# A change to a kernel

A Trainium2 kernel in raw Bass for eight cores. Each change is traced through the code before it is run; then its result is given, and at the end why.

## The inputs

From the reference program:

~~~python
kernel_name = 'mk_seq_postln_d1_jaxref_1024_83fb88'
def setup_inputs(seed: int = 0):
    np.random.seed(seed)
    _w = jnp.asarray
    def _L0_attn_setup():
        import jax, jax.numpy as jnp
        import numpy as np
        D_MODEL = 1024
        NUM_HEADS = 16
        HEAD_DIM = D_MODEL // NUM_HEADS
        key = jax.random.key(seed)
        ks = jax.random.split(key, 7)
        B, T, C = (4, 2048, D_MODEL)
        s = 1.0 / np.sqrt(C)
        return {'x': jax.random.normal(ks[0], (B, T, C), dtype=jnp.float32), 'ln_gamma': jnp.ones((C,), dtype=jnp.float32), 'ln_beta': jnp.zeros((C,), dtype=jnp.float32), 'w_qkv': jax.random.normal(ks[1], (C, 3 * C), dtype=jnp.float32) * s, 'b_qkv': jnp.zeros((3 * C,), dtype=jnp.float32), 'w_out': jax.random.normal(ks[2], (C, C), dtype=jnp.float32) * s, 'b_out': jnp.zeros((C,), dtype=jnp.float32)}
    _L0_attn_in = _L0_attn_setup()
    def _L0_ffn_setup():
        import jax, jax.numpy as jnp
        import numpy as np
        D_MODEL = 1024
        M = 64
        INNER = 16
        key = jax.random.key(seed)
        ks = jax.random.split(key, 9)
        def init(k, shape, fan_in):
            bound = 1.0 / np.sqrt(fan_in)
            return jax.random.uniform(k, shape, jnp.float32, -bound, bound)
        x = jax.random.normal(ks[0], (16, 4096, D_MODEL), dtype=jnp.float32)
        Win = init(ks[1], (D_MODEL, M), D_MODEL)
        bin_ = init(ks[2], (M,), D_MODEL)
        W1 = init(ks[3], (M, INNER), 1)
        b1 = init(ks[4], (M, INNER), 1)
        W2 = init(ks[5], (M, INNER), INNER)
        b2 = init(ks[6], (M,), INNER)
        Wout = init(ks[7], (M, D_MODEL), M)
        bout = init(ks[8], (D_MODEL,), M)
        return {'x': x, 'Win': Win, 'bin_': bin_, 'W1': W1, 'b1': b1, 'W2': W2, 'b2': b2, 'Wout': Wout, 'bout': bout}
    _L0_ffn_in = _L0_ffn_setup()
    _d = {
        "L0_attn_x": _L0_attn_in["x"],
        "L0_attn_ln_gamma": _L0_attn_in["ln_gamma"],
        "L0_attn_ln_beta": _L0_attn_in["ln_beta"],
        "L0_attn_w_qkv": _L0_attn_in["w_qkv"],
        "L0_attn_b_qkv": _L0_attn_in["b_qkv"],
        "L0_attn_w_out": _L0_attn_in["w_out"],
        "L0_attn_b_out": _L0_attn_in["b_out"],
        "L0_ffn_Win": _L0_ffn_in["Win"],
        "L0_ffn_bin_": _L0_ffn_in["bin_"],
        "L0_ffn_W1": _L0_ffn_in["W1"],
        "L0_ffn_b1": _L0_ffn_in["b1"],
        "L0_ffn_W2": _L0_ffn_in["W2"],
        "L0_ffn_b2": _L0_ffn_in["b2"],
        "L0_ffn_Wout": _L0_ffn_in["Wout"],
        "L0_ffn_bout": _L0_ffn_in["bout"],
    }
    _x0 = _d["L0_attn_x"]
    _d["L0_attn_x"] = jax.random.normal(jax.random.fold_in(jax.random.key(seed), 1), (4, 4096, 1024), dtype=_x0.dtype)
    del _x0
    return _d
~~~

## The kernel

This version passes the check below. Parts that the changes do not touch are left out, as marked.

~~~python
from contextlib import ExitStack
import numpy as np
import ml_dtypes
import concourse.bass as bass
import concourse.mybir as mybir
from concourse.alu_op_type import AluOpType
from concourse.bass_utils import run_bass_kernel_spmd
F32 = mybir.dt.float32
BF16 = mybir.dt.bfloat16
AF = mybir.ActivationFunctionType
AX = mybir.AxisListType
ALU = AluOpType
T_FULL = 4096
T_OWN = 2048
C = 1024
NPAIR = 8
NQT = 4
NKT = 32
NIT = NPAIR * NQT
RUN = NKT // 2
DSTEPS = 3 * RUN
PHASE2 = NPAIR * DSTEPS
TOTAL = NIT * RUN
CUTS = {"Q": [(320 * i, 320) for i in range(4)] + [(1280 + 256 * i, 256) for i in range(3)],
        "K": [(320 * i, 320) for i in range(12)] + [(3840, 256)],
        "V": [(1024 * i + o, w) for i in range(4) for o, w in ((0, 384), (384, 384), (768, 256))]}
TAIL0 = PHASE2 - 16
RUNS = [(p, qt) for p in range(NPAIR) for qt in range(3)]
RUNS += [(p, 3) for p in reversed(range(NPAIR))]
EPS = 1e-5
MINUS_LN8 = -2.0794415416798357
def group0(n, r):
    return 3 * n + r if n < 4 else 12 + 2 * (n - 4) + r
def normalised(j):
    g = (j + 3) // 4
    return j + 1 - g, g
def side_units():
    q, k, v, b = ([(kind, n) for n in range(w)] for kind, w in (("Q", 7), ("K", 13), ("V", 12), ("B", 4)))
    order = q + k[:2] + b[:1] + k[2:9] + b[1:2] + k[9:] + v[:2] + b[2:3] + v[2:4] + b[3:] + v[4:]
    return {4 * (i // 3) + 1 + i % 3: u for i, u in enumerate(order)}
def tail_units():
    rows = """O0 -- O0, O0 -- O0, O0 -- O0, O0 O0 --,
        O1 T0 T0, O1 -- T0, T0 -- S0, H0 O1 H0, H0 O1 H0, H0 O1 H0, H0 H0 G0, F0 O1 F0,
        F0 O1 F0, F0 O1 F0, F0 T1 F0, T1 T1 T1, S1 H1 H1, H1 O2 H1, H1 O2 H1, H1 O2 H1,
        G1 O2 F1, O2 F1 F1, O2 F1 F1, O2 F1 F1, O2 F1 T2, T2 -- --, -- T2 --, T2 S2 H2,
        H2 H2 H2, H2 H2 H2, H2 G2 F2, F2 F2 F2, F2 F2 F2, F2 -- --"""
    u, count = {}, {}
    for gap, row in enumerate(rows.split(",")):
        for k, name in enumerate(row.split()):
            if name == "--":
                continue
            n = count[name] = count.get(name, -1) + 1
            part = (n // 2, n % 2) if name[0] in "OF" else (n, 0)
            u[TAIL0 + 4 * gap + 1 + k] = (name[0], int(name[1])) + part
    return u
def chore_steps():
    at = {}
    unit = {u: D for D, u in TAIL.items()}
    def ready(c):
        kind, s, tt = c
        last = tt - tt % 2 + 1
        if kind in "ab":
            return unit["O", s, tt, "ab".index(kind)]
        if kind in "cd":
            return unit["F", s, tt, "cd".index(kind)]
        if kind in "nx":
            return at.get(("b", s, last), TOTAL) + 4 if kind == "n" else at.get(("n", s, tt), TOTAL)
        if kind == "y":
            return at.get(("d", s, last), TOTAL) + 4
        return at.get(("y", s - 2, tt), TOTAL) + (7 if s == 2 else 24)
    def due(c):
        kind, s, tt = c
        if kind in "nx":
            return unit["T", s, tt, 0] - 1
        if kind == "r":
            return unit["O", s, tt, 0] - 1 if s < 3 else TOTAL + 9
        return ready(c) + (4 if kind in "abcd" else 6)
    todo = [(k, s, tt) for s in range(3) for tt in range(4) for k in "abnxcdy"]
    todo += [("r", s, tt) for s in (2, 3) for tt in range(4)]
    for D in range(TAIL0, TOTAL):
        now = [c for c in todo if ready(c) <= D]
        if now:
            c = min(now, key=due)
            at[c] = D
            todo.remove(c)
    return at
def unit_at(D):
    if D % 4 == 0:
        return ("Z", D // 4 - 1) if D else None
    if D >= TAIL0:
        return TAIL.get(D)
    return UNITS[D % DSTEPS] if D < PHASE2 - DSTEPS else None
def count_misc():
    m = {}
    for n in range(2, 4):
        m["B", 0, n] = len(m)
    for D in range(TOTAL + 1):
        u = unit_at(D)
        if u and D >= TAIL0 and D % 4:
            m[u] = len(m)
        elif u:
            m[("Z", 0, u[1]) if u[0] == "Z" else (u[0], D // DSTEPS + 1, u[1])] = len(m)
    return m
UNITS = side_units()
TAIL = tail_units()
CHORE = chore_steps()
CHORE_AT = {D: c for c, D in CHORE.items()}
MISC = count_misc()
D_MAX = [d for d in UNITS if UNITS[d] == ("B", 3)][0]
def build_nc():
    nc = bass.Bass("TRN2", target_bir_lowering=False)
    def IN(name, shape, dt=F32):
        return nc.dram_tensor(name, shape, dt, kind="ExternalInput").ap()
    x_hbm = IN("x", [T_FULL, C])
    wqkv = IN("wqkv", [C, 3 * C])
# ... lines 116 to 126 left out
    kv_hbm = nc.dram_tensor("kv", [6, 2, 128, T_FULL], BF16).ap()
    zd_hbm = nc.dram_tensor("zd", [NPAIR * NQT, 4, 512], F32).ap()
    rd_hbm = nc.dram_tensor("rd", [NPAIR * NQT, 2, 512], F32).ap()
    out_hbm = nc.dram_tensor("out", [T_OWN, C], F32, kind="ExternalOutput").ap()
    es = ExitStack()
    with es:
        def SB(name, shape, dt):
            return es.enter_context(nc.sbuf_tensor(name, shape, dt))
        def SEM(name):
            return es.enter_context(nc.semaphore(name))
# ... lines 137 to 151 left out
        with ExitStack() as e1:
            def S1(name, shape, dt):
                return e1.enter_context(nc.sbuf_tensor(name, shape, dt))
            def P1(name, shape, dt):
                return e1.enter_context(nc.psum_tensor(name, shape, dt))
            def SEM1(name):
                return e1.enter_context(nc.semaphore(name))
# ... lines 159 to 204 left out
            t_g0, a_g0 = SEM1("t_g0"), SEM1("a_g0")
            t_m, v_m = SEM1("t_m"), SEM1("v_m")
            v_sq, v_nmb, v_bd, a_bd, v_negB = (
                SEM1("v_sq"), SEM1("v_nmb"), SEM1("v_bd"), SEM1("a_bd"), SEM1("v_negB"))
            t_s, a_exp = SEM1("t_s"), SEM1("a_exp")
            t_pv, v_pv, v_z, v_zr, v_fin = (
                SEM1("t_pv"), SEM1("v_pv"), SEM1("v_z"), SEM1("v_zr"), SEM1("v_fin"))
            v_za = SEM1("v_za")
            d_z = [SEM1("d_z0"), SEM1("d_z1"), SEM1("d_z2"), SEM1("d_z3")]
            d_sp = [SEM1("d_sp0"), SEM1("d_sp1")]
            d_kv = [SEM1("d_kv0"), SEM1("d_kv1")]
            d_r = [SEM1(f"d_r{i}") for i in range(8)]
            d_last = [SEM1(f"d_last{i}") for i in range(4)]
            v_xr, v_bn1, v_st1, a_ln1, a_rs1, v_x2 = (
                SEM1("v_xr"), SEM1("v_bn1"), SEM1("v_st1"), SEM1("a_ln1"), SEM1("a_rs1"),
                SEM1("v_x2"))
            d_bf, v_bf, d_bo = SEM1("d_bf"), SEM1("v_bf"), SEM1("d_bo")
            v_bn2, v_st2, a_ln2, a_rs2, v_out = (
                SEM1("v_bn2"), SEM1("v_st2"), SEM1("a_ln2"), SEM1("a_rs2"), SEM1("v_out"))
            t_a, v_u, v_nmr, a_x2bf, t_x2T, a_x2T = (
                SEM1("t_a"), SEM1("v_u"), SEM1("v_nmr"), SEM1("a_x2bf"), SEM1("t_x2T"),
                SEM1("a_x2T"))
            t_sT, a_sT, t_h, a_h, v_h, t_g, a_g, t_f, v_u2, v_nmr2, a_out = (
                SEM1("t_sT"), SEM1("a_sT"), SEM1("t_h"), SEM1("a_h"), SEM1("v_h"), SEM1("t_g"),
                SEM1("a_g"), SEM1("t_f"), SEM1("v_u2"), SEM1("v_nmr2"), SEM1("a_out"))
            def utile(s, tt):
                o = (4 * (s % 2) + tt) * C
                return u_sb[:, o:o + C]
# ... lines 233 to 236 left out
            def bank(b, rows=128):
                return banks_ps[0:rows, b * 512:b * 512 + 512]
# ... lines 239 to 243 left out
            def w_cols(m):
                return wqkv[:, 128 * m:128 * m + 128].rearrange(
                    "(kc p) c -> p kc c", p=128)
            def q_part(p, x0, w):
                if x0 >= 1536:
                    return q_of(p, 3)[:, x0 - 1536:x0 - 1536 + w]
                return qT_sb[:, (p % 2) * 1536 + x0:(p % 2) * 1536 + x0 + w]
            def kv_buf(p):
                return (p % 2) * T_FULL
            def wq(p, r, kc, lo, hi):
                o = (p % 2) * 3072 + r * 1024 + kc * 128
                return wq_sb[:, o + lo:o + hi]
            def xhT(kc, lo, hi):
                return xhq_sb[:, kc * T_FULL + lo:kc * T_FULL + hi]
            def xt_block(u, k):
                o = (u % 3) * 2048 + k * 512
                return tp_ps[:, o:o + 512]
            with nc.Block() as block:
                @block.sync
                def _(y):
# ... lines 264 to 273 left out
                    for it in range(NIT):
                        za = zacc_sb[:, (it % 2) * 512:(it % 2) * 512 + 512]
                        y.wait_ge(v_z, it + 1)
                        y.dma_start(out=zd_hbm[it], in_=za[0:128:32, :]).then_inc(d_z[0], 16)
                        y.wait_ge(d_z[0], 16 * (it + 1))
                        y.dma_start(out=zc_sb[:].rearrange("p (g j) -> p g j", g=4),
                                    in_=zd_hbm[it].rearrange("g (p j) -> p g j", j=4),
                                    allow_slow_non_contiguous=True).then_inc(d_z[1], 16)
                        y.wait_ge(v_zr, it + 1)
                        y.dma_start(out=rd_hbm[it].rearrange("h (p j) -> p h j", j=4),
                                    in_=zr_sb[:].rearrange("p (h j) -> p h j", h=2),
                                    allow_slow_non_contiguous=True).then_inc(d_z[2], 16)
                        y.wait_ge(d_z[2], 16 * (it + 1))
                        for h in range(2):
                            y.dma_start(out=zb_sb[64 * h:64 * h + 64, :],
                                        in_=rd_hbm[it, h, :].partition_broadcast(64)
                                        ).then_inc(d_z[3], 16)
                    for tt in range(4):
                        if tt < 3:
# ... lines 293 to 302 left out
                def _(g):
                    def weights(p):
                        for r, m in enumerate((8 + p, 16 + p, p)):
                            o = (p % 2) * 3072 + r * 1024
                            g.dma_start(
                                out=wq_sb[:, o:o + 1024].rearrange("p (kc c) -> p kc c", kc=8),
                                in_=w_cols(m)).then_inc(d_w[p % 2], 16)
                    def spill(p):
                        kb = kv_buf(p)
                        for r, src in enumerate((kT_sb, v_sb)):
                            g.dma_start(out=kv_hbm[p, r], in_=src[:, kb:kb + T_FULL]
                                        ).then_inc(d_sp[p % 2], 16)
# ... lines 315 to 327 left out
                    g.wait_ge(a_g0, 20)
                    spill(0)
                    for p in range(2, NPAIR):
                        if p == 2:
                            g.wait_ge(t_g0, 20)
                        else:
                            g.wait_ge(t_m, MISC["V", p - 2, 11] + 1)
                        weights(p)
                        if p - 1 < 6:
                            g.wait_ge(v_m, MISC["V", p - 1, 11] + 1)
                            spill(p - 1)
                    def residual(s, tt):
                        b = 4 * (s % 2) + tt
                        if s >= 2:
                            g.wait_ge(d_o[b], 16)
                        row0 = s * 512 + tt * 128
                        g.dma_start(out=utile(s, tt), in_=x_hbm[row0:row0 + 128, :]
                                    ).then_inc(d_r[b], 16)
                    def restore(p):
                        kb = kv_buf(p)
                        g.wait_ge(d_sp[p % 2], 32 * (p // 2 + 1))
                        g.wait_ge(t_pv, 24 + 6 - p)
                        g.dma_start(out=kT_sb[:, kb:kb + T_FULL], in_=kv_hbm[p, 0]
                                    ).then_inc(d_kv[p % 2], 16)
                        g.wait_ge(d_z[3], 32 * (24 + 6 - p))
                        g.dma_start(out=v_sb[:, kb:kb + T_FULL], in_=kv_hbm[p, 1]
                                    ).then_inc(d_kv[p % 2], 16)
                    def store(s, tt):
                        row0 = s * 512 + tt * 128
                        g.wait_ge(v_out, 4 * s + tt + 1)
                        g.dma_start(out=out_hbm[row0:row0 + 128, :], in_=utile(s, tt)
                                    ).then_inc(d_o[4 * (s % 2) + tt], 16)
                    g.wait_ge(t_m, MISC["V", 7, len(CUTS["V"]) - 1] + 1)
                    g.dma_start(out=bffo_sb, in_=bffo[None, :]).then_inc(d_bf, 16)
                    g.dma_start(out=boutbc_sb, in_=bout.partition_broadcast(128)
                                ).then_inc(d_bo, 16)
                    for tt in range(4):
                        residual(0, tt)
                    for dst, src in (
                            (wout_sb.rearrange("p (kc m) -> p kc m", kc=8),
# ... lines 368 to 376 left out
                    for k in range(3):
                        g.dma_start(out=wfo_sb[64 + k:65 + k, :],
                                    in_=parts_sb[:, k * C:(k + 1) * C]).then_inc(d_wt, 16)
                    g.wait_ge(d_z[3], 32 * 22)
                    for tt in range(4):
                        residual(1, tt)
                    restore(5)
                    restore(4)
                    for tt in range(4):
                        store(0, tt)
                        residual(2, tt)
                    restore(3)
                    restore(2)
                    for tt in range(2):
                        store(1, tt)
                        residual(3, tt)
                    restore(1)
                    for tt in range(2, 4):
                        store(1, tt)
                        residual(3, tt)
                    restore(0)
                    for tt in range(4):
                        store(2, tt)
                @block.vector
                def _(v):
# ... lines 402 to 455 left out
                    def squares(p, ci):
                        kb, qb = kv_buf(p), (p % 2) * 1536
                        if ci == 0:
                            v.wait_ge(v_m, MISC["Q", p, 6] + 1)
                            qs = qT_sb[:, qb:qb + 1536]
                            v.tensor_tensor(sq_sb[:, 0:1536], qs, qs, op=ALU.mult)
                            dst, src = sq_sb[:, 1536:2048], q_of(p, 3)
                        else:
                            v.wait_ge(v_m, MISC["K", p, 6 * ci] + 1)
                            v.wait_ge(t_m, MISC["B", p, ci - 1] + 1)
                            dst = sq_sb[:]
                            src = kT_sb[:, kb + 2048 * (ci - 1):kb + 2048 * ci]
                        v.tensor_tensor(dst, src, src, op=ALU.mult).then_inc(v_sq)
                    def bound(p, ci):
                        m = MISC["B", p, ci]
                        v.wait_ge(t_m, m + 1)
                        if ci < 3:
                            if p == 0:
                                v.tensor_reduce(nm_sb[:, 0:1], misc_ps[:, 0:16],
                                                axis=AX.X, op=ALU.max)
                                v.tensor_reduce(nm_sb[:, 1:2], misc_ps[:, 16:48],
                                                axis=AX.X, op=ALU.max).then_inc(v_m)
                                v.wait_ge(v_m, m + 1)
                            else:
                                v.tensor_reduce(nm_sb[:, ci:ci + 1], misc_ps,
                                                axis=AX.X, op=ALU.max).then_inc(v_m)
                                if ci < 2:
                                    return
                                v.wait_ge(v_m, m + 1)
                                v.tensor_tensor(nm_sb[:, 1:2], nm_sb[:, 1:2], nm_sb[:, 2:3],
                                                op=ALU.max).then_inc(v_bd)
                                v.wait_ge(v_bd, p)
                            v.wait_ge(d_const, 48)
                            for h in range(2):
                                ins = v.tensor_scalar(
                                    nmb_sb[:, 128 * h:128 * h + 128], onesb_sb[:],
                                    nm_sb[:, h:h + 1], None, op0=ALU.mult, op1=ALU.bypass)
                            ins.then_inc(v_nmb)
                        else:
                            v.tensor_reduce(
                                nm_sb[:, 4:6],
                                misc_ps[:, 0:256].rearrange("p (h c) -> p h c", h=2),
                                axis=AX.X, op=ALU.max).then_inc(v_m)
                    def negB(p):
                        v.wait_ge(a_bd, 3 * p + 3)
                        v.tensor_scalar(negB_sb[:, p:p + 1], nm_sb[:, 9:10], -1.0, -1.0,
                                        op0=ALU.mult, op1=ALU.add).then_inc(v_negB)
                    def read_unit(p, u):
                        kind, n = u
                        if kind == "B":
                            bound(p, n)
                            return
                        x0, w = CUTS[kind][n]
                        o, ps = kv_buf(p) + x0, misc_ps[:, 0:w]
                        v.wait_ge(t_m, MISC[kind, p, n] + 1)
                        if kind == "K" and n == 0 and p >= 2:
                            v.wait_ge(d_sp[p % 2], 32 * (p // 2))
                        if kind == "V":
                            v.tensor_copy(v_sb[:, o:o + w], ps).then_inc(v_m)
                        elif kind == "K":
                            v.tensor_scalar(kT_sb[:, o:o + w], ps, bqkvT_sb[:, 8 + p:9 + p],
                                            None, op0=ALU.add, op1=ALU.bypass).then_inc(v_m)
                            if n in (6, 12):
                                squares(p, n // 6)
                        else:
                            v.tensor_scalar(q_part(p, x0, w), ps, bqkvT_sb[:, p:p + 1],
                                            None, op0=ALU.add, op1=ALU.bypass).then_inc(v_m)
                            if n == 6:
                                squares(p, 0)
                    def read_sums(b):
                        it, k = b // 4, b % 4
                        za = zacc_sb[:, (it % 2) * 512:(it % 2) * 512 + 512]
                        v.wait_ge(t_m, MISC["Z", 0, b] + 1)
                        if k == 0:
                            if it >= 2:
                                v.wait_ge(d_z[0], 16 * (it - 1))
                            v.tensor_copy(za, misc_ps).then_inc(v_m)
                        else:
                            v.wait_ge(v_m, MISC["Z", 0, b - 1] + 1)
                            v.tensor_tensor(za, misc_ps, za, op=ALU.add).then_inc(v_m)
                        if k == 3:
                            v.wait_ge(v_m, MISC["Z", 0, b] + 1)
                            v.engine_nop().then_inc(v_z)
                    def pv_out(it):
                        v.wait_ge(t_pv, it + 1)
                        v.tensor_copy(pvs_sb[:, (it % 2) * 512:(it % 2) * 512 + 512],
                                      pv_ps).then_inc(v_pv)
                    def reciprocals(it):
                        zc = zc_sb[:].rearrange("p (h e j) -> p h e j", h=2, e=2)
                        v.wait_ge(d_z[1], 16 * (it + 1))
                        if it >= 1:
                            v.wait_ge(d_z[2], 16 * it)
                        zr = zr_sb[:].rearrange("p (h j) -> p h j", h=2)
                        v.tensor_tensor(zr, zc[:, :, 0, :], zc[:, :, 1, :],
                                        op=ALU.add).then_inc(v_za)
                        v.wait_ge(v_za, 2 * it + 1)
                        v.reciprocal(zr_sb[:], zr_sb[:]).then_inc(v_zr)
                    def finish(it):
                        p, qt = RUNS[it]
                        pvs = pvs_sb[:, (it % 2) * 512:(it % 2) * 512 + 512]
                        o = p * T_OWN + qt * 512
                        v.wait_ge(d_z[3], 32 * (it + 1))
                        v.wait_ge(v_pv, it + 1)
                        v.tensor_tensor(pvs, pvs, zb_sb[:], op=ALU.mult).then_inc(v_za)
                        v.wait_ge(v_za, 2 * it + 2)
                        v.tensor_scalar(attnT_sb[:, o:o + 512], pvs, bqkvT_sb[:, 16 + p:17 + p],
                                        None, op0=ALU.add, op1=ALU.bypass).then_inc(v_fin)
                    for ci in range(2, 4):
                        bound(0, ci)
                    negB(0)
                    def split_bias(k):
                        part = parts_sb[:, (k // 2) * C:(k // 2 + 1) * C]
                        if k == 0:
                            v.wait_ge(t_m, MISC["V", 7, len(CUTS["V"]) - 1] + 1)
                            v.memset(wfo_sb[64:128, :], 0.0)
                            v.memset(gT_sb[64:128, :], 0.0)
                            v.wait_ge(d_bf, 16)
                        else:
                            v.wait_ge(v_bf, k)
                        if k % 2 == 0:
                            v.tensor_copy(part, bffo_sb).then_inc(v_bf)
                        else:
                            v.tensor_tensor(bffo_sb, bffo_sb, part,
                                            op=ALU.subtract).then_inc(v_bf)
                    def x_plus_bias(s, tt):
                        ut = utile(s, tt)
                        v.wait_ge(d_bo, 16)
                        v.wait_ge(d_r[4 * (s % 2) + tt], 16 * (1 + s // 2))
                        v.scalar_tensor_tensor(ut, ut, 2.0, boutbc_sb, op0=ALU.mult,
                                               op1=ALU.add).then_inc(v_xr)
# ... lines 586 to 609 left out
                    def chore(c):
                        kind, s, tt = c
                        n = 4 * s + tt
                        if kind == "a":
                            v.wait_ge(v_m, MISC["O", s, tt, 0] + 1)
                            half_stats(s, tt, 0, v_st1, 0)
                        elif kind == "b":
                            v.wait_ge(v_m, MISC["O", s, tt, 1] + 1)
                            half_stats(s, tt, 1, v_st1, 0).then_inc(v_bn1)
                            v.wait_ge(v_bn1, n + 1)
                            join_stats(s, tt, v_st1, 0)
                        elif kind == "n":
                            v.wait_ge(a_rs1, n // 2 + 1)
                            if s >= 1:
                                v.wait_ge(t_m, MISC["T", s - 1, tt, 0] + 1)
                            scaled(x2bf(tt), s, tt, 0)
                        elif kind == "x":
                            scaled(utile(s, tt), s, tt, 0).then_inc(v_x2)
                        elif kind == "c":
                            v.wait_ge(v_m, MISC["F", s, tt, 0] + 1)
                            half_stats(s, tt, 0, v_st2, 16)
                        elif kind == "d":
                            v.wait_ge(v_m, MISC["F", s, tt, 1] + 1)
                            half_stats(s, tt, 1, v_st2, 16).then_inc(v_bn2)
                            v.wait_ge(v_bn2, n + 1)
# ... lines 635 to 640 left out
                    def read_tail(u):
                        kind, s, tt, nh = u
                        v.wait_ge(t_m, MISC[u] + 1)
                        uh = utile(s, tt)[:, nh * 512:nh * 512 + 512] if kind in "OF" else None
                        if kind == "O":
                            v.wait_ge(v_xr, 4 * s + tt + 1)
                            v.tensor_tensor(uh, misc_ps, uh, op=ALU.add).then_inc(v_m)
                        elif kind == "T":
                            v.tensor_copy(x2T_sb.rearrange("p (kc t) -> p kc t", kc=8)[
                                              :, :, tt * 128:tt * 128 + 128],
                                          misc_ps.bitcast(BF16).rearrange(
                                              "p (kc t) -> p kc t", kc=8)).then_inc(v_m)
                        elif kind == "S":
                            v.tensor_scalar(sT_sb, misc_ps[0:64, :], bin_sb, None,
                                            op0=ALU.add, op1=ALU.bypass).then_inc(v_m)
                        elif kind == "H":
                            v.tensor_scalar(hT_sb[:, tt * 512:tt * 512 + 512], misc_ps,
                                            b1T_sb[:, tt:tt + 1], 0.0,
                                            op0=ALU.add, op1=ALU.max).then_inc(v_m)
                        elif kind == "G":
                            v.tensor_scalar(gT_sb[0:64, :], misc_ps[0:64, :], b2_sb, None,
                                            op0=ALU.add, op1=ALU.bypass).then_inc(v_m)
                        else:
                            v.wait_ge(v_x2, 4 * s + tt + 1)
                            v.tensor_tensor(uh, misc_ps, uh, op=ALU.add).then_inc(v_m)
                    for D in range(TOTAL):
                        u = unit_at(D)
                        if u and u[0] == "Z":
                            read_sums(u[1])
                            if D % RUN == 0:
                                pv_out(D // RUN - 1)
                        elif u and D < TAIL0:
                            read_unit(D // DSTEPS + 1, u)
                        elif u:
                            read_tail(u)
                        if D in CHORE_AT:
                            chore(CHORE_AT[D])
                        if TAIL0 - 14 <= D < TAIL0 - 9:
                            split_bias(D - (TAIL0 - 14))
                        if D == TAIL0 - 9:
                            v.memset(gT_sb[64:67, :], 1.0)
                        if TAIL0 - 4 <= D < TAIL0:
                            x_plus_bias(0, D - (TAIL0 - 4))
                        if PHASE2 - 6 <= D < PHASE2 - 2:
                            x_plus_bias(1, D - (PHASE2 - 6))
                        if D >= RUN and D % RUN == 6:
                            reciprocals(D // RUN - 1)
                        if D >= RUN and D % RUN == 14:
                            finish(D // RUN - 1)
                        if D < PHASE2 - DSTEPS and D % DSTEPS == D_MAX + 6:
                            negB(D // DSTEPS + 1)
                    read_sums(TOTAL // 4 - 1)
                    pv_out(NIT - 1)
                    reciprocals(NIT - 1)
                    finish(NIT - 1)
                    def scaled_mean(tt, m0, nmr):
                        m, r = m0 + 2 * (4 + tt), m0 // 2 + 4 + tt
# ... lines 698 to 734 left out
                def _(s):
# ... lines 736 to 770 left out
                    for n in range(8):
# ... lines 772 to 779 left out
                        evac0(n, 1)
                    def bound(p):
                        s.wait_ge(v_m, MISC["B", p, 3] + 1)
                        if p >= 1:
                            s.wait_ge(v_negB, p)
                        s.activation(out=nm_sb[:, 6:8], in_=nm_sb[:, 4:6],
                                     func=AF.Ln, bias=0.0).then_inc(a_bd)
                        s.wait_ge(a_bd, 3 * p + 1)
                        s.activation(out=nm_sb[:, 8:9], in_=nm_sb[:, 7:8], func=AF.Identity,
                                     scale=0.5, bias=mln8_ap).then_inc(a_bd)
                        s.wait_ge(a_bd, 3 * p + 2)
                        s.activation(out=nm_sb[:, 9:10], in_=nm_sb[:, 6:7], func=AF.Exp,
                                     scale=0.5, bias=nm_sb[:, 8:9]).then_inc(a_bd)
# ... lines 793 to 804 left out
                    for i in range(NIT * NKT):
                        p, qt = RUNS[i // NKT]
                        if i % NKT == 0 and qt == 0:
                            s.wait_ge(v_negB, p + 1)
                        if i >= 16 and i % 8 == 0:
                            s.wait_ge(t_m, MISC["Z", 0, i // 8 - 2] + 1)
                        s.wait_ge(t_s, i + 1)
                        s.activation(
                            out=PT_sb[:, (i % 16) * 1024:(i % 16) * 1024 + 1024],
                            in_=score_ps[:, (i % 3) * 1024:(i % 3) * 1024 + 1024],
                            func=AF.Exp, bias=negB_sb[:, p:p + 1],
                            scale=0.125).then_inc(a_exp)
                        D = i // 2
                        if i % 2 == 0 and D < PHASE2 - DSTEPS and D % DSTEPS == D_MAX + 3:
                            bound(D // DSTEPS + 1)
                        if i % 2 == 0 and D >= TAIL0:
                            for n in range(0, 12, 2):
                                if D == CHORE["b", n // 4, n % 4 + 1] + 2:
                                    rstd_tail(n, 2, 0, v_st1, a_ln1, a_rs1, n // 2 + 1)
                                if D == CHORE["d", n // 4, n % 4 + 1] + 2:
                                    rstd_tail(n, 2, 16, v_st2, a_ln2, a_rs2, n // 2 + 1)
# ... lines 826 to 858 left out
                def _(t):
                    t.wait_ge(d_const, 48)
                    def k_or_q(ps, p, r, x0):
                        for kc in range(8):
                            for h in range(2):
# ... lines 864 to 868 left out
                        return ins
                    def values(ps, p, x0):
                        for blk in range(ps.shape[-1] // 128):
                            o = x0 + blk * 128
# ... lines 873 to 911 left out
                    for n in range(8):
# ... lines 913 to 916 left out
                        if n < 4:
                            group(n, 2)
                    def bound(p, ci):
                        m = MISC["B", p, ci]
                        if m >= 1:
                            t.wait_ge(v_m, m)
                        if ci < 3 and p:
                            t.wait_ge(v_sq, 3 * p + ci + 3)
                            for g in range(4):
                                ins = t.matmul(misc_ps[32 * g:32 * g + 32, :], onesb_sb[:, 0:32],
                                               sq_sb[:, g * 512:g * 512 + 512],
                                               start=True, stop=True, skip_group_check=True)
                        elif ci < 3:
                            t.wait_ge(v_sq, 5)
                            for c in range(48):
                                ins = t.matmul(misc_ps[:, c:c + 1],
                                               sq0_sb[:, c * 128:c * 128 + 128],
                                               onesb_sb[:, 0:1], start=True, stop=True,
                                               skip_group_check=True)
                        else:
                            t.wait_ge(v_nmb, p + 1)
                            for h in range(2):
                                ins = t.matmul(misc_ps[:, 128 * h:128 * h + 128],
                                               nmb_sb[:, 128 * h:128 * h + 128], identf_sb[:],
                                               start=True, stop=True, skip_group_check=True)
                        ins.then_inc(t_m)
                    def unit(p, u):
                        kind, n = u
                        if kind == "B":
                            bound(p, n)
                            return
                        x0, w = CUTS[kind][n]
                        t.wait_ge(v_m, MISC[kind, p, n])
                        if kind == "Q" and n == 0:
                            t.wait_ge(d_w[p % 2], 48 * (p // 2 + 1))
                        if kind == "V":
                            ins = values(misc_ps[:, 0:w], p, x0)
                        else:
                            ins = k_or_q(misc_ps[:, 0:w], p, 0 if kind == "K" else 2, x0)
                        ins.then_inc(t_m)
                    def sums(b):
                        m = MISC["Z", 0, b]
                        t.wait_ge(v_m, m)
                        for j in range(4):
                            for g in range(4):
                                i = 8 * b + 2 * j + g % 2
                                o = (i % 16) * 1024 + (g // 2) * 512
                                ins = t.matmul(misc_ps[32 * g:32 * g + 32, :], onesb_sb[:, 0:32],
                                               PT_sb[:, o:o + 512], start=j == 0, stop=j == 3,
                                               skip_group_check=True)
                        ins.then_inc(t_m)
                    def scores(i):
                        it, kt = i // NKT, i % NKT
                        p, qt = RUNS[it]
                        kb, o = kv_buf(p), (i % 3) * 1024
                        k0, q = kb + kt * 128, q_of(p, qt)
                        if kt == 0 and qt == 0 and p >= 1:
                            t.wait_ge(v_m, MISC["K", p, 12] + 1)
                        if kt == 0 and qt == 3 and p < 6:
                            t.wait_ge(d_kv[p % 2], 32 * ((7 - p) // 2))
                        t.matmul(score_ps[:, o:o + 512], kT_sb[0:64, k0:k0 + 128],
                                 q[0:64, :], start=True, stop=True)
                        t.matmul(score_ps[:, o + 512:o + 1024], kT_sb[64:128, k0:k0 + 128],
                                 q[64:128, :], start=True, stop=True).then_inc(t_s)
                    def weigh(i):
                        it, kt = i // NKT, i % NKT
                        p, qt = RUNS[it]
                        pt, vc = (i % 16) * 1024, kv_buf(p) + kt * 128
                        a, b = kt == 0, kt == NKT - 1
                        if a and qt == 0 and p >= 1:
                            t.wait_ge(v_m, MISC["V", p, 11] + 1)
                        if i == 0:
                            t.wait_ge(a_g0, 20)
                        if a and it >= 1:
                            t.wait_ge(v_pv, it)
                        t.matmul(pv_ps[0:64, :], v_sb[:, vc:vc + 64], PT_sb[:, pt:pt + 512],
                                 start=a, stop=b, skip_group_check=True)
# ... lines 994 to 1030 left out
                    def tail_unit(u):
                        kind, s, tt, nh = u
                        t.wait_ge(v_m, MISC[u])
                        if kind == "O":
                            if s + tt + nh == 0:
                                t.wait_ge(d_wt, 128)
                            if tt + nh == 0:
                                t.wait_ge(v_fin, 22 + s)
                            ins = project_out(misc_ps, s, tt, nh, range(7, -1, -1))
                        elif kind == "T":
                            t.wait_ge(v_x2, 4 * s + tt + 1)
                            ins = transposed(misc_ps, tt)
                        elif kind == "S":
                            ins = small_in(misc_ps[0:64, :])
                        elif kind == "H":
                            ins = hidden(misc_ps, tt)
                        elif kind == "G":
                            ins = small_out(misc_ps[0:64, :], range(8))
                        else:
                            ins = ffn_out(misc_ps, tt, nh)
                        ins.then_inc(t_m)
                    t.wait_ge(a_g0, 19)
                    bound(0, 2)
                    t.wait_ge(a_xt, 8)
                    scores(0)
                    scores(1)
                    bound(0, 3)
                    for D in range(TOTAL + 1):
                        t.wait_ge(a_exp, min(2 * D + 1, NIT * NKT))
                        if D < TOTAL - 1:
                            scores(2 * D + 2)
                            scores(2 * D + 3)
                        u = unit_at(D)
                        if u and u[0] == "Z":
                            sums(u[1])
                        elif u and D < TAIL0:
                            unit(D // DSTEPS + 1, u)
                        elif u:
                            tail_unit(u)
                        if D >= 1:
                            weigh(2 * D - 2)
                            weigh(2 * D - 1)
                    t.wait_ge(a_exp, NIT * NKT)
                    t.wait_ge(v_fin, NIT - 1)
                    for tt in range(4):
                        for nh in range(2):
                            if (tt, nh) == (3, 0):
                                t.wait_ge(v_pv, NIT)
                            if (tt, nh) == (3, 1):
                                t.wait_ge(v_m, len(MISC))
                            project_out(bank(2 * tt + nh), 3, tt, nh, range(7, 0, -1))
                    t.wait_ge(v_fin, NIT)
                    for tt in range(4):
                        for nh in range(2):
# ... lines 1085 to 1109 left out
_NC_CACHE = {}
def kernel(**inputs):
# ... lines 1112 to 1126 left out
    M, INNER = 64, 16
# ... lines 1128 to 1169 left out
~~~

## The check

Each version is built for the chip and then run in the instruction-level simulator with its race detector on. The run must end, and the outputs must be finite and agree with the reference within bounds. A version can fail by a data race, a semaphore race, a deadlock, NaN or inf, wrong values, a read of memory that it has not written, or a refusal by the build. The simulator fills memory that was never written with NaN and refuses most reads of bytes that still belong to an earlier tile.

## Change 1, to the kernel above

~~~diff
--- before.py
+++ after.py
@@ -21,9 +21,18 @@
 DSTEPS = 3 * RUN
 PHASE2 = NPAIR * DSTEPS
 TOTAL = NIT * RUN
-CUTS = {"Q": [(320 * i, 320) for i in range(4)] + [(1280 + 256 * i, 256) for i in range(3)],
-        "K": [(320 * i, 320) for i in range(12)] + [(3840, 256)],
-        "V": [(1024 * i + o, w) for i in range(4) for o, w in ((0, 384), (384, 384), (768, 256))]}
+def value_cuts(n):
+    cuts, x0 = [], 0
+    for i in range(n):
+        w = 128 * (2 + (i + 1) * (32 - 2 * n) // n - i * (32 - 2 * n) // n)
+        cuts.append((x0, w))
+        x0 += w
+    return cuts
+CUTS = {}
+for p in range(1, NPAIR):
+    CUTS["Q", p] = [(320 * i, 320) for i in range(4)] + [(1280 + 256 * i, 256) for i in range(3)]
+    CUTS["K", p] = [(320 * i, 320) for i in range(12)] + [(3840, 256)]
+    CUTS["V", p] = value_cuts(12 if p == 1 else 13)
 TAIL0 = PHASE2 - 16
 RUNS = [(p, qt) for p in range(NPAIR) for qt in range(3)]
 RUNS += [(p, 3) for p in reversed(range(NPAIR))]
@@ -35,8 +44,11 @@
     g = (j + 3) // 4
     return j + 1 - g, g
 def side_units():
-    q, k, v, b = ([(kind, n) for n in range(w)] for kind, w in (("Q", 7), ("K", 13), ("V", 12), ("B", 4)))
-    order = q + k[:2] + b[:1] + k[2:9] + b[1:2] + k[9:] + v[:2] + b[2:3] + v[2:4] + b[3:] + v[4:]
+    order = []
+    for p in range(1, NPAIR):
+        q, k, v = ([(kind, p, n) for n in range(len(CUTS[kind, p]))] for kind in "QKV")
+        b = [("B", p, n) for n in range(4)]
+        order += q + k[:2] + b[:1] + k[2:9] + b[1:2] + k[9:] + v[:2] + b[2:3] + v[2:3] + b[3:] + v[3:]
     return {4 * (i // 3) + 1 + i % 3: u for i, u in enumerate(order)}
 def tail_units():
     rows = """O0 -- O0, O0 -- O0, O0 -- O0, O0 O0 --,
@@ -78,6 +90,8 @@
     todo = [(k, s, tt) for s in range(3) for tt in range(4) for k in "abnxcdy"]
     todo += [("r", s, tt) for s in (2, 3) for tt in range(4)]
     for D in range(TAIL0, TOTAL):
+        if D % RUN in (0, 14):
+            continue
         now = [c for c in todo if ready(c) <= D]
         if now:
             c = min(now, key=due)
@@ -89,7 +103,7 @@
         return ("Z", D // 4 - 1) if D else None
     if D >= TAIL0:
         return TAIL.get(D)
-    return UNITS[D % DSTEPS] if D < PHASE2 - DSTEPS else None
+    return UNITS.get(D)
 def count_misc():
     m = {}
     for n in range(2, 4):
@@ -99,14 +113,14 @@
         if u and D >= TAIL0 and D % 4:
             m[u] = len(m)
         elif u:
-            m[("Z", 0, u[1]) if u[0] == "Z" else (u[0], D // DSTEPS + 1, u[1])] = len(m)
+            m[("Z", 0, u[1]) if u[0] == "Z" else u] = len(m)
     return m
 UNITS = side_units()
 TAIL = tail_units()
 CHORE = chore_steps()
 CHORE_AT = {D: c for c, D in CHORE.items()}
 MISC = count_misc()
-D_MAX = [d for d in UNITS if UNITS[d] == ("B", 3)][0]
+MAXIMA = {D: u[1] for D, u in UNITS.items() if u[0] == "B" and u[2] == 3}
 def build_nc():
     nc = bass.Bass("TRN2", target_bir_lowering=False)
     def IN(name, shape, dt=F32):
@@ -213,6 +227,7 @@
             d_z = [SEM1("d_z0"), SEM1("d_z1"), SEM1("d_z2"), SEM1("d_z3")]
             d_sp = [SEM1("d_sp0"), SEM1("d_sp1")]
             d_kv = [SEM1("d_kv0"), SEM1("d_kv1")]
+            d_vv = [SEM1("d_vv0"), SEM1("d_vv1")]
             d_r = [SEM1(f"d_r{i}") for i in range(8)]
             d_last = [SEM1(f"d_last{i}") for i in range(4)]
             v_xr, v_bn1, v_st1, a_ln1, a_rs1, v_x2 = (
@@ -331,10 +346,10 @@
                         if p == 2:
                             g.wait_ge(t_g0, 20)
                         else:
-                            g.wait_ge(t_m, MISC["V", p - 2, 11] + 1)
+                            g.wait_ge(t_m, MISC["V", p - 2, len(CUTS["V", p - 2]) - 1] + 1)
                         weights(p)
                         if p - 1 < 6:
-                            g.wait_ge(v_m, MISC["V", p - 1, 11] + 1)
+                            g.wait_ge(v_m, MISC["V", p - 1, len(CUTS["V", p - 1]) - 1] + 1)
                             spill(p - 1)
                     def residual(s, tt):
                         b = 4 * (s % 2) + tt
@@ -349,15 +364,14 @@
                         g.wait_ge(t_pv, 24 + 6 - p)
                         g.dma_start(out=kT_sb[:, kb:kb + T_FULL], in_=kv_hbm[p, 0]
                                     ).then_inc(d_kv[p % 2], 16)
-                        g.wait_ge(d_z[3], 32 * (24 + 6 - p))
                         g.dma_start(out=v_sb[:, kb:kb + T_FULL], in_=kv_hbm[p, 1]
-                                    ).then_inc(d_kv[p % 2], 16)
+                                    ).then_inc(d_vv[p % 2], 16)
                     def store(s, tt):
                         row0 = s * 512 + tt * 128
                         g.wait_ge(v_out, 4 * s + tt + 1)
                         g.dma_start(out=out_hbm[row0:row0 + 128, :], in_=utile(s, tt)
                                     ).then_inc(d_o[4 * (s % 2) + tt], 16)
-                    g.wait_ge(t_m, MISC["V", 7, len(CUTS["V"]) - 1] + 1)
+                    g.wait_ge(t_m, MISC["V", 7, len(CUTS["V", 7]) - 1] + 1)
                     g.dma_start(out=bffo_sb, in_=bffo[None, :]).then_inc(d_bf, 16)
                     g.dma_start(out=boutbc_sb, in_=bout.partition_broadcast(128)
                                 ).then_inc(d_bo, 16)
@@ -382,15 +396,19 @@
                         residual(1, tt)
                     restore(5)
                     restore(4)
-                    for tt in range(4):
+                    for tt in range(2):
                         store(0, tt)
                         residual(2, tt)
                     restore(3)
+                    for tt in range(2, 4):
+                        store(0, tt)
+                        residual(2, tt)
                     restore(2)
-                    for tt in range(2):
-                        store(1, tt)
-                        residual(3, tt)
+                    store(1, 0)
                     restore(1)
+                    residual(3, 0)
+                    store(1, 1)
+                    residual(3, 1)
                     for tt in range(2, 4):
                         store(1, tt)
                         residual(3, tt)
@@ -500,12 +518,12 @@
                         v.wait_ge(a_bd, 3 * p + 3)
                         v.tensor_scalar(negB_sb[:, p:p + 1], nm_sb[:, 9:10], -1.0, -1.0,
                                         op0=ALU.mult, op1=ALU.add).then_inc(v_negB)
-                    def read_unit(p, u):
-                        kind, n = u
+                    def read_unit(u):
+                        kind, p, n = u
                         if kind == "B":
                             bound(p, n)
                             return
-                        x0, w = CUTS[kind][n]
+                        x0, w = CUTS[kind, p][n]
                         o, ps = kv_buf(p) + x0, misc_ps[:, 0:w]
                         v.wait_ge(t_m, MISC[kind, p, n] + 1)
                         if kind == "K" and n == 0 and p >= 2:
@@ -566,7 +584,7 @@
                     def split_bias(k):
                         part = parts_sb[:, (k // 2) * C:(k // 2 + 1) * C]
                         if k == 0:
-                            v.wait_ge(t_m, MISC["V", 7, len(CUTS["V"]) - 1] + 1)
+                            v.wait_ge(t_m, MISC["V", 7, len(CUTS["V", 7]) - 1] + 1)
                             v.memset(wfo_sb[64:128, :], 0.0)
                             v.memset(gT_sb[64:128, :], 0.0)
                             v.wait_ge(d_bf, 16)
@@ -670,7 +688,7 @@
                             if D % RUN == 0:
                                 pv_out(D // RUN - 1)
                         elif u and D < TAIL0:
-                            read_unit(D // DSTEPS + 1, u)
+                            read_unit(u)
                         elif u:
                             read_tail(u)
                         if D in CHORE_AT:
@@ -683,12 +701,12 @@
                             x_plus_bias(0, D - (TAIL0 - 4))
                         if PHASE2 - 6 <= D < PHASE2 - 2:
                             x_plus_bias(1, D - (PHASE2 - 6))
-                        if D >= RUN and D % RUN == 6:
+                        if D >= RUN and D % RUN == 8:
                             reciprocals(D // RUN - 1)
                         if D >= RUN and D % RUN == 14:
                             finish(D // RUN - 1)
-                        if D < PHASE2 - DSTEPS and D % DSTEPS == D_MAX + 6:
-                            negB(D // DSTEPS + 1)
+                        if D - 4 in MAXIMA:
+                            negB(MAXIMA[D - 4])
                     read_sums(TOTAL // 4 - 1)
                     pv_out(NIT - 1)
                     reciprocals(NIT - 1)
@@ -815,8 +833,8 @@
                             func=AF.Exp, bias=negB_sb[:, p:p + 1],
                             scale=0.125).then_inc(a_exp)
                         D = i // 2
-                        if i % 2 == 0 and D < PHASE2 - DSTEPS and D % DSTEPS == D_MAX + 3:
-                            bound(D // DSTEPS + 1)
+                        if i % 2 == 0 and D - 2 in MAXIMA:
+                            bound(MAXIMA[D - 2])
                         if i % 2 == 0 and D >= TAIL0:
                             for n in range(0, 12, 2):
                                 if D == CHORE["b", n // 4, n % 4 + 1] + 2:
@@ -940,12 +958,12 @@
                                                nmb_sb[:, 128 * h:128 * h + 128], identf_sb[:],
                                                start=True, stop=True, skip_group_check=True)
                         ins.then_inc(t_m)
-                    def unit(p, u):
-                        kind, n = u
+                    def unit(u):
+                        kind, p, n = u
                         if kind == "B":
                             bound(p, n)
                             return
-                        x0, w = CUTS[kind][n]
+                        x0, w = CUTS[kind, p][n]
                         t.wait_ge(v_m, MISC[kind, p, n])
                         if kind == "Q" and n == 0:
                             t.wait_ge(d_w[p % 2], 48 * (p // 2 + 1))
@@ -973,7 +991,7 @@
                         if kt == 0 and qt == 0 and p >= 1:
                             t.wait_ge(v_m, MISC["K", p, 12] + 1)
                         if kt == 0 and qt == 3 and p < 6:
-                            t.wait_ge(d_kv[p % 2], 32 * ((7 - p) // 2))
+                            t.wait_ge(d_kv[p % 2], 16 * ((7 - p) // 2))
                         t.matmul(score_ps[:, o:o + 512], kT_sb[0:64, k0:k0 + 128],
                                  q[0:64, :], start=True, stop=True)
                         t.matmul(score_ps[:, o + 512:o + 1024], kT_sb[64:128, k0:k0 + 128],
@@ -983,8 +1001,12 @@
                         p, qt = RUNS[it]
                         pt, vc = (i % 16) * 1024, kv_buf(p) + kt * 128
                         a, b = kt == 0, kt == NKT - 1
-                        if a and qt == 0 and p >= 1:
-                            t.wait_ge(v_m, MISC["V", p, 11] + 1)
+                        if qt == 0 and p >= 1:
+                            for n, (x0, w) in enumerate(CUTS["V", p]):
+                                if x0 == kt * 128:
+                                    t.wait_ge(v_m, MISC["V", p, n] + 1)
+                        if a and qt == 3 and p < 6:
+                            t.wait_ge(d_vv[p % 2], 16 * ((7 - p) // 2))
                         if i == 0:
                             t.wait_ge(a_g0, 20)
                         if a and it >= 1:
@@ -1056,15 +1078,21 @@
                     scores(1)
                     bound(0, 3)
                     for D in range(TOTAL + 1):
-                        t.wait_ge(a_exp, min(2 * D + 1, NIT * NKT))
-                        if D < TOTAL - 1:
+                        if D in TAIL and TAIL[D][0] in "OSG" and D < TOTAL - 1:
+                            t.wait_ge(a_exp, 2 * D)
                             scores(2 * D + 2)
+                            t.wait_ge(a_exp, 2 * D + 1)
                             scores(2 * D + 3)
+                        else:
+                            t.wait_ge(a_exp, min(2 * D + 1, NIT * NKT))
+                            if D < TOTAL - 1:
+                                scores(2 * D + 2)
+                                scores(2 * D + 3)
                         u = unit_at(D)
                         if u and u[0] == "Z":
                             sums(u[1])
                         elif u and D < TAIL0:
-                            unit(D // DSTEPS + 1, u)
+                            unit(u)
                         elif u:
                             tail_unit(u)
                         if D >= 1:
~~~

### Trace

1. The diff, hunk by hunk:
   - `CUTS` becomes keyed by (kind, pair), and `value_cuts` gives 12 V cuts for pair 1 and 13 for the others.
   - `side_units` makes one global list, so `UNITS.get(D)` replaces `UNITS[D % DSTEPS]`.
   - `chore_steps` skips every step with `D % RUN in (0, 14)`.
   - MISC keys follow, and `MAXIMA` replaces `D_MAX`.
   - `d_vv` is a new semaphore pair, and the V half of `restore` moves to it. The `d_z[3]` wait goes.
   - The gpsimd tail order changes: restore(3) and restore(1) move up among stores and residuals.
   - `reciprocals` moves from 6 to 8, `negB` to +4, and the ScalarE `bound` to +2.
   - `weigh` waits per V cut and on `d_vv`.
   - The main TensorE loop splits the `a_exp` wait at O, S and G units.

2. Cuts. With n=13 the widths in 128-column blocks are 2,2,3,2,3,2,3,2,3,2,3,2,3, a sum of 32. With n=12 they are 2,3,3 four times, also 32. The widest is 384 columns, which fits one 512-column fp32 bank.

3. Side schedule. Pair 1 has 7+13+12+4 = 36 units and each later pair 37, so 258 in all. The last is at index 257, D = 4*85+1+2 = 343, below TAIL0 = 368. For pair 7 (first index 221), K12 is index 242, D=323; B3 is 247, D=330; V12 is D=343. Scores of pair 7 start at D=335 and wait for K12. `negB(7)` falls at D=334, and the ScalarE `bound` is emitted at i=664, before i=672 waits `v_negB`. Do the late V units cross with `weigh`? Cut 12 starts at block 29, used by weigh(701) at D=351, while its unit is at 343; cut 6 (block 14, D=344) has its unit at 335. Each cut's first block is covered by `t.wait_ge(v_m, MISC["V", p, n] + 1)`.

4. `d_vv`. Odd pairs restore 5, 3, 1, with waits 16, 32, 48; even pairs 4, 2, 0 take the same values. restore(3) is issued after `t_pv` 27, which follows the weigh of pair 5 that waited for 16, so no two in-flight increments share a wait. The dropped `d_z[3]` wait did not guard v_sb: `t_pv` already says that the last weigh of the slot's holder has completed.

5. Split `a_exp`. scores(2D+2) overwrites slot (2D+2)%3, last read by exp 2D-1, and `a_exp >= 2D` covers exactly that. scores(2D+3) waits for 2D+1. Weigh uses 2D-2 and 2D-1, also covered.

6. Now the chore skip. Tail positions come from D = 368+4*gap+1+k. O0 units: (0,0) 369, (0,1) 371, (1,0) 373, (1,1) 375, (2,0) 377, (2,1) 379, (3,0) 381, (3,1) 382. T0 units are at 386, 387, 391 ("O1 -- T0", gap 5, k=2) and 393. O1(0,0) is 385. Skipped steps include 368, 382 (382%16=14) and 384 (384%16=0).

7. Old packing, as a baseline. a00 369, b00 371, a01 373, b01 375, a02 377, b02 379, n00 380, x00 381, a03 382, n01 383, x01 384, b03 385, a10 386. n02 becomes ready at 385+4 = 389 and is placed there; x02 follows at 390. That is one step before T0 tile 2 at 391, so there is no slack.

8. New packing by the same `min(now, key=due)`:
   - Up to 380 nothing differs: b02 379, n00 380.
   - 381: x00 (due 385) ties with a03 (385); `todo` order puts tile 0 first, so x00.
   - 382: skipped.
   - 383: a03 (385) precedes n01 and b03 (386 each).
   - 384: skipped.
   - 385: n01 and b03 tie at 386; n01 is earlier in `todo`.
   - 386: x01 and b03 tie at 386; x01 is earlier.
   - 387: b03.
   - 388: a10. 389: b10.
   - n02 is ready at `at[("b", 0, 3)] + 4` = 391, so it is placed at 391. x02 is ready only once n02 is placed, so 392 at the earliest.

9. Does anything require x02 before 392? At D=391 TensorE runs `tail_unit(("T", 0, 2, 0))`, which does `t.wait_ge(v_x2, 4 * s + tt + 1)`, that is v_x2 >= 3. The printed increment is `scaled(utile(s, tt), s, tt, 0).then_inc(v_x2)` in chore x. By the end of VectorE's step 390 only x00 and x01 have run, so v_x2 = 2.

10. Can VectorE reach step 392 first? Its loop at D=391 runs the unit before the chore: `read_tail(u)` begins `v.wait_ge(t_m, MISC[u] + 1)`. That value is the increment of this same T unit, by `ins.then_inc(t_m)` after the v_x2 wait. TensorE waits for v_x2 = 3 and VectorE for t_m; neither program can pass. The left-out part of `chore` (its y and r kinds) cannot help: no y is ready before the F0 units at 413, and r comes after y. Both streams are in program order, so this holds under any timing.

11. Is the mark in step 9 sensitive to a miscounted tie? For x02 by 390, n02 must be placed by 389 and b03 by 385. Between O0(3,1) at 382 and 385 the only usable slots are 383 and 385. b03 took neither, because a03 was due earlier and n01 came first in the list. The table rows and due rules are untouched by the diff. The finding stands.

12. Remaining places, briefly. `reciprocals` at 8 still precedes `finish` at 14, and zc_sb is overwritten only after the sync queue has passed `v_zr`. Spill waits of 32*(p//2) still match three spills per parity. In the tail, residual(2,2) and (2,3) now sit behind restore(3), which waits for `t_pv` 27, near D=432. Chore r needs those residuals, which would be another ordering to watch, but it comes after D=391.

13. Weighing: the cuts, `d_vv` and split score waits close on printed lines. The two lost chore slots push b03 from 385 to 387 and x02 from 390 to 392, past the T unit at 391 that needs it. The forecast is a certain circular wait between TensorE and VectorE at D=391, met before the other tail reorderings matter, so the run is expected to stop in a deadlock.

Verdict before the run: it deadlocks (chance of passing: 3 in 100).

### Result

The version deadlocked.

~~~text
DeadlockException: Deadlock detected!
simulate(): machine quiescent with 5 timeline(s) still parked — deadlock:
  Core 0: PE waits for DVE, DVE waits for PE.
  Core 0: PE is stuck at I-18329 (EventSemaphore, just before kernel.py:1031): v_x2 (Sem174) is 2 and must be >= 3. DVE I-2309 (TensorScalarPtr, kernel.py:625) would add 1, but comes 7 instructions after I-2302, where DVE is stuck; 13 more instructions would add to it.
  Core 0: DVE is stuck at I-2302 (EventSemaphore, just before kernel.py:667): t_m (Sem132) is 369 and must be >= 370. PE I-18337 (Matmult, kernel.py:1031) would add 1, but comes 8 instructions after I-18329, where PE is stuck; 108 more instructions would add to it.
  Core 0: ACT is stuck at I-4974 (EventSemaphore, just before kernel.py:830): t_s (Sem139) is 786 and must be >= 787. PE I-18344 (Matmult, kernel.py:997) would add 1, but comes 15 instructions after I-18329, where PE is stuck; 237 more instructions would add to it.
  Core 0: PL is stuck at I-506 (EventSemaphore, just before kernel.py:365): t_pv (Sem141) is 24 and must be >= 25. PE I-18507 (Matmult, kernel.py:1016) would add 1, but comes 178 instructions after I-18329, where PE is stuck; 7 more instructions would add to it.
  Core 0: SP is stuck at I-315 (EventSemaphore, just before kernel.py:298): v_zr (Sem144) is 23 and must be >= 24. DVE I-2314 (Reciprocal, kernel.py:570) would add 1, but comes 12 instructions after I-2302, where DVE is stuck; 8 more instructions would add to it.
~~~

## Trying a fix

Steps 8 to 10 hold: PE's `v_x2` of 2 against 3 and DVE's `t_m` of 369 against 370 meet at tile 2. The same lost slots break later deadlines: chore y, first in ties, pushes x of (1, 3) to 431, where its T1 unit already waits.

~~~diff
--- before.py
+++ after.py
@@ -53,5 +53,5 @@
 def tail_units():
     rows = """O0 -- O0, O0 -- O0, O0 -- O0, O0 O0 --,
-        O1 T0 T0, O1 -- T0, T0 -- S0, H0 O1 H0, H0 O1 H0, H0 O1 H0, H0 H0 G0, F0 O1 F0,
+        O1 T0 --, O1 T0 T0, T0 -- S0, H0 O1 H0, H0 O1 H0, H0 O1 H0, H0 H0 G0, F0 O1 F0,
         F0 O1 F0, F0 O1 F0, F0 T1 F0, T1 T1 T1, S1 H1 H1, H1 O2 H1, H1 O2 H1, H1 O2 H1,
         G1 O2 F1, O2 F1 F1, O2 F1 F1, O2 F1 F1, O2 F1 T2, T2 -- --, -- T2 --, T2 S2 H2,
@@ -87,5 +87,5 @@
         if kind == "r":
             return unit["O", s, tt, 0] - 1 if s < 3 else TOTAL + 9
-        return ready(c) + (4 if kind in "abcd" else 6)
+        return ready(c) + (4 if kind in "abcd" else 8)
     todo = [(k, s, tt) for s in range(3) for tt in range(4) for k in "abnxcdy"]
     todo += [("r", s, tt) for s in (2, 3) for tt in range(4)]
~~~

With T0 tile 1 at 390, b of (0, 3) takes 385, and x of tiles 1, 2 and 3 takes 387, 390 and 392, each before its T unit. With y due at 8, x of (1, 3) lands at 429, and x of (2, 1), (2, 2), (2, 3) at 467, 473, 475, before 469, 474, 477. The skip of steps 0 and 14 stays. The risk is a hidden race in the new restore order or in left-out lines, which looks small. Chance of passing: 86 in 100.

The patched version passed the check.

The pass confirms that the two edits together end the deadlock, and nothing more: neither was run alone, and the patched version was not run on a chip. It is a cure, since the producers now precede their T units, with no wait added. The skip stays whole; given up are T0 tile 1 at 387 and the earlier priority of chore y. The later miss at 431 rests on the hand count.

## Why change 1 failed

The rule comes from the code and the message: each engine follows its program order, so a chore must stand at least one step before the unit that needs it, because `read_tail(u)` runs ahead of the chore in the same step. Before the change x02 fell at 390, one step before 391, only because 382 and 384 were usable.

`due` is a priority and reserves no slot. By hand, at 428 n13 and y01 are both due at 430, and y01 stands earlier in `todo`; n13 then takes 429, 430 is skipped, and x13 gets 431, the step of its own T unit. Removing slots thus asks for slack before each such unit, in the table or in the dues.

A chip would hang too, since the Trainium skill's page on debugging hangs names unsatisfiable semaphore waits as a cause.

The trace in hindsight. The forecast was right, by the real cause. Steps 8 to 10 decided it, and `t_s` at 786 agrees with D=391.

Steps 2, 3, 4 and 6 hold as recounted: both width lists, K12 of pair 7 at 323, B3 at 330, V12 at 343, the `d_vv` waits 16, 32, 48 and the tail positions. Step 10's F0 start at 413 holds too. The trace stopped its packing at 392, so it did not reach the miss at 431.

Step 10's remark on y and r and step 12's use of residuals by chore r touch left-out lines. Step 12's order of residual(2, 2) behind restore(3) is unchanged in the patched version, which passed, so that doubt closes for the check.

To carry over. When a change removes slots from a greedy schedule that feeds in-order engine programs, work out the new packing through each consumer's step, to the end of the schedule. Check that every producer falls strictly before that step when the same step's earlier read waits for the consumer.
